# A change to a kernel

A Trainium2 kernel in raw Bass. Each change is traced through the code before it is run; then its result is given, and at the end why.

## The inputs

From the reference program:

~~~python
kernel_name = 'mk_gnn_ffn_d1_gnn_r8_df4d04'
~~~

The reference program's inputs, by name, type and shape:

~~~text
x: float32 [12500, 256]
src: int32 [200000]
dst: int32 [200000]
L0_gnn_W1: float32 [256, 256]
L0_gnn_b1: float32 [256]
L0_gnn_W2: float32 [256, 256]
L0_gnn_b2: float32 [256]
L0_gnn_W3: float32 [256, 256]
L0_gnn_b3: float32 [256]
L0_ffn_W_gat: float32 [256, 16]
L0_ffn_att_src: float32 [4, 4]
L0_ffn_att_dst: float32 [4, 4]
L0_ffn_b_gat: float32 [16]
L0_ffn_ln_gamma: float32 [16]
L0_ffn_ln_beta: float32 [16]
L0_ffn_W1: float32 [4, 256, 512]
L0_ffn_b1: float32 [4, 512]
L0_ffn_W2: float32 [4, 512, 256]
L0_ffn_b2: float32 [4, 256]
L0_ffn_edge_index: int32 [2, 131072]
~~~

## The kernel

This version passes the check below. Parts that the changes do not touch are left out, as marked.

~~~python
from contextlib import ExitStack
import concourse.bass as bass
from concourse import mybir
ALU = mybir.AluOpType
ACT = mybir.ActivationFunctionType
F32 = mybir.dt.float32
BF16 = mybir.dt.bfloat16
I32 = mybir.dt.int32
AX = mybir.AxisListType
P = 128
U = 16
# ... lines 12 to 18 stand in the diff
class Chain:
    def __init__(self, eng, sem):
        self.eng, self.sem, self.n = eng, sem, 0
    def __call__(self, ins):
# ... lines 23 to 25 left out
def build(nc, x, src, dst, gnn_w, gnn_b, w_gat, att_src, att_dst, b_gat, ln_gamma, ln_beta,
          ew1, eb1, ew2, eb2, edges2, out):
    N, D = x.shape
    NB = -(-N // P)
    TAIL = N - (NB - 1) * P
    KD = D // P
    NE, _, HID = ew1.shape
    KH = HID // P
    HE = w_gat.shape[1]
    NH = HE // NE
    GW = HE + 2 * NH
# ... lines 37 to 43 stand in the diff
    PAIRS = NB // 2
    assert 4 * LAPS * U + sum(LAST) == C1 and max(LAST) <= U and len(LAST) <= 4 and 0 < REST1 <= C1
    assert E2 == P * COLS2 and COLS2 == 1024
    assert NB % 2 == 0 and N < 1 << SRC_BITS
    table = nc.dram_tensor("feature_table", (NB * P, D), F32).ap()
    gat_table = nc.dram_tensor("attention_table", (NB * P, GW), F32).ap()
# ... lines 50 to 56 stand in the diff
    with ExitStack() as ctx:
        def sb(name, shape, dt=F32):
            return ctx.enter_context(nc.sbuf_tensor(name, shape, dt))
# ... lines 60 to 73 left out
        ps = ctx.enter_context(nc.psum_tensor("ps", [P, 8, 512], F32))
        acc = sb("acc", [P, NB * D])
        iota = sb("iota", [P, P])
        ident = sb("ident", [P, P])
        lower = sb("lower", [P, P])
        ones = sb("ones", [P, P])
        zeros = sb("zeros", [P, P])
# ... lines 81 to 88 stand in the diff
        dinv = sb("dinv", [P, NB])
        onehot = sb("onehot", [P, 2, U, P])
        work = sb("work", [P, 2 * U * D])
        stats = sb("stats", [P, NB, 6])
        mv = sb("mv", [P, NB, 2])
        rstd = sb("rstd", [P, NB])
        eps = sb("eps", [P, 1])
        gw_sb = sb("gw_sb", [P, 3, KD, D])
# ... lines 97 to 130 left out
        s_c, s_iota = sem("constants_ready"), sem("iota_done")
        s_w = sem("weights_loaded")
        with nc.Block() as block:
            @block.gpsimd
            def _(pool):
# ... lines 136 to 143 left out
                nc.gpsimd.memset(lower[:], 1.0).then_inc(s_iota, 1)
# ... lines 145 to 147 left out
                nc.gpsimd.affine_select(out=lower[:], in_=lower[:], compare_op=ALU.is_gt, fill=0.0,
                                        base=0, pattern=[[1, P]], channel_multiplier=-1).then_inc(s_c, 1)
            @block.sync
            def _(sp):
                for i in range(3):
                    sp.dma_start(gw_sb[:, i], gnn_w[i].rearrange("(k p) n -> p k n", p=P)).then_inc(s_w, 16)
                    sp.dma_start(gb_sb[:, i], gnn_b[i].rearrange("(a n) -> a n", a=1).broadcast_to([P, D])).then_inc(s_w, 16)
                sp.dma_start(wg_sb[:, :, 0:HE], w_gat.rearrange("(k p) n -> p k n", p=P)).then_inc(s_w, 16)
                for i, v in enumerate((att_src.rearrange("h e -> (h e)"), att_dst.rearrange("h e -> (h e)"),
                                       b_gat, ln_gamma, ln_beta)):
                    sp.dma_start(row16[:, i], v.rearrange("(a n) -> a n", a=1).broadcast_to([P, HE])).then_inc(s_w, 16)
# ... lines 159 to 165 left out
        def make_hots(dve, rows, halves, lo16, hi16, s_made, s_free, loops, ahead, beside):
            lo, hi = hot_tiles(rows)
            dve.sem_inc(s_free, 2)
            per = halves // loops
            assert per * loops == halves and per % 2 == 0
            for c in range(loops):
                ahead(c)
                with dve.Fori(c * per // 2, (c + 1) * per // 2) as g:
                    for a in range(2):
                        dve.wait_ge(s_free, g * 2 + (a + 1))
# ... lines 176 to 178 left out
                        nc.vector.tensor_tensor(hi[a], iota_rep[0:rows, 0:NB],
                                                hi16[0:rows, at].unsqueeze(1).broadcast_to([rows, NB, U]),
                                                ALU.is_equal).then_inc(s_made, 1)
                        beside(g * 2 + a)
        def count_hots(pe, rows, halves, to, s_made, s_free, s_done):
            lo, hi = hot_tiles(rows)
            nc.tensor.matmul(to, ident[:], zeros[:, 0:NB], start=True, stop=False)
            with pe.Fori(0, halves // 2) as g:
                for a in range(2):
                    pe.wait_ge(s_made, g * 2 + (a + 1))
                    for k in range(U):
                        mm = nc.tensor.matmul(to, lo[a][:, :, k], hi[a][:, :, k], start=False, stop=False)
                    mm.then_inc(s_free, 1)
            nc.tensor.matmul(to, ident[:], zeros[:, 0:NB], start=False, stop=True).then_inc(s_done, 1)
# ... lines 193 to 214 left out
        def sort_keys(dve, link, keys, C, upper, bits, flips, t, s_turn, s_back, first=0):
# ... lines 216 to 251 left out
        def turn_keys(pe, keys, C, s_turn, s_back, first=0):
# ... lines 253 to 258 left out
            for k in range(7):
                for side, steps in ((0, k + 1), (1, depth)):
                    turned += 1
                    pe.wait_ge(s_turn, turned)
                    for j in range(C // P):
                        mm = nc.tensor.transpose(flat[side][:, j * P:(j + 1) * P], a[:, j * P:(j + 1) * P], ident[:])
# ... lines 265 to 267 left out
        class SecondGraph:
            def __init__(self):
                C = COLS2
                at = [P * U // 2, 0]
                def area(n, dt=F32, of=0):
                    home = (work[:], HG[:].rearrange("p b f -> p (b f)"))[of]
                    a = home[:, at[of]:at[of] + n]
                    at[of] += n
                    assert at[of] <= (2 * U * D, NB * GW)[of]
                    return a.bitcast(dt) if dt != F32 else a
# ... lines 278 to 291 left out
            def begin(self):
# ... lines 293 to 297 left out
            def on_sync(self, sp):
                sp.dma_start(self.dst_i, edges2[1].rearrange("(p c) -> p c", p=P)).then_inc(self.s_in, 16)
                sp.dma_start(self.src_i, edges2[0].rearrange("(p c) -> p c", p=P)).then_inc(self.s_in, 16)
                sp.dma_start(first_dram[0:E2].rearrange("(p a b) f -> p a (b f)", p=P, a=32),
                             zeros[:].unsqueeze(1).broadcast_to([P, 32, P])).then_inc(self.s_z, 16)
                sp.dma_start(run_dram[E2:E2 + P], zeros[:, 0:RW]).then_inc(self.s_z, 16)
            def on_tensor(self, pe):
# ... lines 305 to 307 left out
                nc.tensor.matmul(ps[:, 4, 0:1], self.down, self.one[5], start=True, stop=True).then_inc(self.s_shd, 1)
                pe.wait_ge(self.s_sh, 2)
                nc.tensor.matmul(ps[:, 4, 1:2], self.up, self.one[1], start=True, stop=True).then_inc(self.s_shd, 1)
                pe.wait_ge(self.s_cc, 1)
                nc.tensor.matmul(ps[:, 6, 0:NB], ones[:], self.cnt, start=True, stop=True)
                nc.tensor.matmul(ps[:, 6, NB:2 * NB], lower[:], self.cnt, start=True, stop=True).then_inc(self.s_pre, 1)
            def on_vector(self, dve):
                C = COLS2
                link = Chain(dve, self.s_d)
                dst_i, src_i, tmp_i, dst_f, firsts, column = (
                    self.dst_i, self.src_i, self.tmp_i, self.dst_f, self.firsts, self.column)
                lo16, hi16, down, up, t, dump = self.lo16, self.hi16, self.down, self.up, self.t, self.dump
                cnt, tot, incl, base, begin, has = self.cnt, self.tot, self.incl, self.base, self.first_of, self.has
# ... lines 321 to 340 left out
                for h in range(C // U):
# ... lines 342 to 346 left out
                    nc.vector.tensor_tensor(hi[h % 2], iota_rep[0:P, 0:NB],
                                            hi16[:, at].unsqueeze(1).broadcast_to([P, NB, U]),
                                            ALU.is_equal).then_inc(self.s_hot, 1)
# ... lines 350 to 364 left out
                prev, cont, nxt, nof, firstf, last, fixable, tt0, tt1, tt2, tt3, _ = self.one
# ... lines 366 to 382 left out
                dve.wait_ge(self.s_shd, 1)
# ... lines 384 to 388 left out
                dve.wait_ge(self.s_shd, 2)
# ... lines 390 to 436 left out
        def order_and_normalise(src_ap, dst_ap):
            at = [P * U // 2]
            def area(n, dt=F32):
                a = work[:, at[0]:at[0] + n]
                at[0] += n
                return a.bitcast(dt) if dt != F32 else a
            C, CK = C1, 2048
            PADDED = -(-C // (2 * U)) * 2 * U
            HALVES = PADDED // U
            assert HALVES == NB
            src_i = idx[0][:]
            dst_i, tmp_i, column = area(C, I32), area(C, I32), area(C)
            rises = dst_f = tmp_i.bitcast(F32)
            keep = keep1[:]
# ... lines 451 to 460 stand in the diff
            free = HG[:].rearrange("p b f -> p (b f)")
            upper = free[:, 0:CK // 2]
            lo16 = idx[1][:, 0:PADDED // 2].bitcast(BF16)
            hi16 = free[:, 0:PADDED // 2].bitcast(BF16)
            assert CK // 2 <= second.column_at and PADDED // 2 <= COLS2
            (s_pad, s_in, s_src, s_d, s_all, s_brk, s_turn, s_back, s_sorted, s_kept, s_keyed, s_hot, s_free, s_cnt, s_cc,
             s_pre, s_sh, s_shd, s_sq, s_z, s_col, s_d2, s_d3, s_st, s_ag, s_sqr, s_ready, s_tw) = (
# ... lines 468 to 478 left out
            with nc.Block() as block:
                @block.sync
                def _(sp):
                    sp.wait_ge(s_pad, 1)
                    most = P - 16
                    def edges(to, v, s_to):
                        for p0, p1 in ((0, most), (most, P - 1)):
                            sp.dma_start(to[p0:p1], v[p0 * C:p1 * C].rearrange("(p c) -> p c", c=C)).then_inc(s_to, 16)
                        sp.dma_start(to[P - 1:P, 0:REST1], v[(P - 1) * C:E1].rearrange("(p c) -> p c", p=1)).then_inc(s_to, 16)
# ... lines 488 to 519 left out
                def _(pe):
                    pe.wait_ge(s_all, 1)
                    nc.tensor.matmul(ps[:, 0, 0:1], ones[:], breaks, start=True, stop=True).then_inc(s_brk, 1)
# ... lines 523 to 526 left out
            with nc.Block() as block:
                @block.sync
                def _(sp):
                    def run():
                        sp.wait_ge(s_sorted, 1)
                        sp.dma_start(key_dram.rearrange("(p c) -> p c", p=P), sorted_in(keys, CK).bitcast(I32)).then_inc(s_kept, 16)
                        sp.wait_ge(s_kept, 16)
                        sp.dma_start(dst_i, key_dram[0:E1P].rearrange("(p c) -> p c", p=P)).then_inc(s_keyed, 16)
# ... lines 535 to 557 left out
            with nc.Block() as block:
                @block.sync
                def _(sp):
# ... lines 561 to 567 stand in the diff
                        end = (c + 1) * PER
                        for s, mine in zip(s_t0, (by_dve, by_act)):
                            sp.wait_ge(s, sum(b < end for b in mine))
# ... lines 571 to 577 stand in the diff
                    link = Chain(dve, s_d3)
                    link(nc.vector.tensor_scalar(tmp_i, dst_i, P - 1, None, ALU.bitwise_and))
                    nc.vector.memset(lo16[:, C:PADDED], float(NO_DST))
                    nc.vector.memset(hi16[:, C:PADDED], float(NO_DST))
# ... lines 582 to 584 left out
                    make_hots(dve, P, HALVES, lo16, hi16, s_hot, s_free, CHUNKS,
                              lambda c: dve.wait_ge(s_xc[c], 32 if c == CHUNKS - 1 else 16),
                              lambda b: nc.vector.bn_stats(stats[:, bass.ds(b, 1)].rearrange("p a s -> p (a s)"),
                                                           acc[:, bass.ds(b * D, D)]).then_inc(s_st, 1))
# ... lines 589 to 601 left out
                        nc.vector.tensor_scalar(acc[:, b * D:(b + 1) * D], acc[:, b * D:(b + 1) * D],
                                                rstd[:, b:b + 1], shift[:, b:b + 1], ALU.mult, ALU.add).then_inc(s_t0[0], 1)
                    nc.vector.memset(down, 0.0)
# ... lines 605 to 636 stand in the diff
                    link(nc.vector.tensor_copy(fix_at[:], tt0))
                    dve.wait_ge(s_pre, 1)
                    link(nc.vector.tensor_copy(tot, ps[:, 6, 0:NB]))
                    link(nc.vector.tensor_tensor_scan(incl, tot, tot, 0.0, ALU.add, ALU.max))
                    link(nc.vector.tensor_tensor(base, incl, tot, ALU.subtract))
                    link(nc.vector.tensor_tensor(begin, base, ps[:, 6, NB:2 * NB], ALU.add))
                    link(nc.vector.tensor_scalar(has, cnt, 1.0, None, ALU.min))
                    link(nc.vector.tensor_tensor(t, begin, cnt, ALU.add))
                    link(nc.vector.tensor_scalar(t, t, -float(E1P + 1), None, ALU.add))
                    link(nc.vector.tensor_tensor(t, t, has, ALU.mult))
                    link(nc.vector.tensor_scalar(t, t, float(E1P), None, ALU.add))
                    link(nc.vector.tensor_copy(take1[:], t))
                @block.tensor
                def _(pe):
                    count_hots(pe, P, HALVES, ps[:, 5, 0:NB], s_hot, s_free, s_cnt)
                    pe.wait_ge(s_cc, 1)
# ... lines 653 to 662 stand in the diff
                    nc.scalar.activation(rstd[:], mv[:, :, 1], ACT.Sqrt, bias=eps[:, 0:1]).then_inc(s_sqr, 1)
                    act.wait_ge(s_cc, 1)
                    nc.scalar.activation(dinv[:], cnt, ACT.Sqrt, bias=ones[:, 0:1]).then_inc(s_sq, 1)
# ... lines 666 to 672 left out
        rows_in = [acc[:, r * wide:(r + 1) * wide].rearrange("p (c f) -> p c f", f=D) for r in range(4)]
        outs = [acc[:, r * wide:(r + 1) * wide].rearrange("p (c f) -> p c f", f=D) for r in (4, 5)]
        outs += [work[:, r * wide:(r + 1) * wide].rearrange("p (c f) -> p c f", f=D) for r in range(2)]
        assert 6 * wide <= NB * D and U * D == 8 * 512
# ... lines 677 to 684 stand in the diff
        def turn_pair(n, r, s_from, s_free, s_to):
            nc.tensor.wait_ge(s_from, n + 1)
            nc.tensor.wait_ge(s_free, n + 1)
            for a in range(2):
                for k in range(KD):
                    mm = nc.tensor.transpose(ps[:, r, (a * KD + k) * P:(a * KD + k + 1) * P],
                                             zst[:, r, a, k * P:(k + 1) * P], ident[:])
            mm.then_inc(s_to, 1)
        s_row = [ctx.enter_context(nc.semaphore(f"rows_in{r}")) for r in range(4)]
        s_node = [ctx.enter_context(nc.semaphore(f"node_sums_in{r}")) for r in range(4)]
        s_fixin, s_fixo = ctx.enter_context(nc.semaphore("gnn_fix_rows_in")), ctx.enter_context(nc.semaphore("gnn_fix_rows_out"))
        def layer(l):
            last = l == 2
            if l == 0:
                second.begin()
            sums_out = outs[0:2] if l == 0 else outs
            S = len(sums_out)
            HELD = 8 if l == 0 else U
            FREE = HELD // 4
# ... lines 704 to 706 left out
            s_out = [sem(f"sums_out{r}" + n_) for r in range(S)]
            s_stg, s_tick, s_c, s_free = (sem(c + n_) for c in (
                "indices_staged", "pool_tick", "columns_summed", "four_copied"))
            s_carry, s_fixd = sem("carries" + n_), sem("fix_done" + n_)
            s_self = [sem(f"own_rows_in{r}" + n_) for r in range(4)]
            s_z, s_zp, s_zt, s_y, s_v, s_u, s_a, s_o = (sem(c + n_) for c in (
                "added", "transposed", "transposed_copied", "weighted", "biased", "activated", "pair_done", "pair_out"))
            s_xi = [sem(f"x_in{r}" + n_) for r in range(4)]
            s_xt = sem("x_tail_in" + n_)
            tails = [(4 * LAPS + j, j, LAPS, size, 4 * LAPS * U + sum(LAST[:j])) for j, size in enumerate(LAST)]
            groups = lambda size: -(-size // 4)
# ... lines 718 to 740 stand in the diff
                        for r in range(4):
                            copies_of(g * (4 * U) + r * U, r % S, g * (4 // S) + r // S, U)
                            put(g * 4 + (4 + r), r)
                    for r in range(4):
                        copies_of((LAPS - 1) * 4 * U + r * U, r % S, (LAPS - 1) * (4 // S) + r // S, U)
                    for m, r, uses, size, c in tails:
                        copies_of(c, m % S, m // S, size)
                    act.sem_inc(s_zt, 4)
                    act.sem_inc(s_u, 4)
                    def turned(n, r):
                        act.wait_ge(s_zp, n + 5)
                        act.wait_ge(s_y, n + 1)
                        nc.scalar.copy(flat2(zt[:, r]), ps[:, r]).then_inc(s_zt, 1)
# ... lines 754 to 756 left out
                    def keep(n, r):
# ... lines 758 to 763 left out
                    skewed(act, PAIRS, (0, turned), *([] if last else [(4, activate), (5, keep)]), period=4)
                @block.gpsimd
                def _(pool):
                    pool.sem_inc(s_c, 4 * U)
                    def gather(m, r):
                        pool.wait_ge(s_stg, m + 1)
# ... lines 770 to 800 stand in the diff
                        for b in (2 * n, 2 * n + 1):
                            nc.gpsimd.indirect_dma_start(
                                out=acc[:, b * D:(b + 1) * D], out_offset=None, in_=sums_dram,
                                in_offset=bass.IndirectOffsetOnAxis(ap=take1[:, b:b + 1], axis=0)).then_inc(s_node[n % 4], 16)
                @block.tensor
                def _(pe):
                    if l == 0:
                        second.on_tensor(pe)
# ... lines 809 to 815 stand in the diff
                        for a in range(2):
                            for k in range(KD):
                                mm = nc.tensor.transpose(ps[:, r, (a * KD + k) * P:(a * KD + k + 1) * P],
                                                         zst[:, r, a, k * P:(k + 1) * P], ident[:])
                        mm.then_inc(s_zp, 1)
                    def weigh(n, r):
                        pe.wait_ge(s_zt, n + 5)
                        pe.wait_ge(s_v, n + 1)
                        for a in range(2):
                            for k in range(KD):
                                mm = nc.tensor.matmul(ps[:, 4 + r, a * D:(a + 1) * D], zt[:, r, a, k * P:(k + 1) * P],
                                                      gw_sb[:, l, k], start=(k == 0), stop=(k == KD - 1),
                                                      skip_group_check=True)
                        mm.then_inc(s_y, 1)
# ... lines 830 to 838 stand in the diff
                            if k % HELD_BY == 0:
                                for j in range(k // 4, min(k + HELD_BY, size + 3) // 4):
                                    before_it = held_by[j % FREE]
# ... lines 842 to 859 stand in the diff
                        dve.wait_ge(s_zp, n + 1)
                        dve.wait_ge(s_node[r], n * 8 + (node_base[r] + 32 - 8 * r))
                        dve.wait_ge(s_self[r], n * 4 + (16 - 4 * r))
                        nc.vector.tensor_tensor(flat2(zst[:, r]), acc[:, bass.ds(n * 2 * D, 2 * D)], flat2(selfs[:, r]),
                                                ALU.add).then_inc(s_z, 1)
# ... lines 865 to 872 left out
                    def keep(n, r):
# ... lines 874 to 879 left out
                    def moments_of(n, r):
                        dve.wait_ge(s_a, n + 5)
                        for a in range(2):
                            b = n * 2 + a
                            nc.vector.bn_stats(stats[:, bass.ds(b, 1)].rearrange("p a s -> p (a s)"),
                                               acc[:, bass.ds(b * D, D)])
                    skewed(dve, PAIRS, (0, add), (3, bias), *([(4, keep), (5, moments_of)] if last else []), period=4)
                @block.sync
                def _(sp):
                    if l == 0:
                        second.on_sync(sp)
                    for r in range(S):
# ... lines 892 to 905 stand in the diff
                            hold(sp, s_z, n - 3)
                        sp.dma_start(selfs[:, r], table[bass.ds(n * 2 * P, 2 * P)].rearrange("(a p) f -> p a f", p=P)).then_inc(s_self[r], 16)
                    def load_x(n, r):
# ... lines 909 to 916 left out
                        sp.dma_start(xin[:, r], x[bass.ds(n * 2 * P, 2 * P)].rearrange("(a p) f -> p a f", p=P)).then_inc(s_xi[r], 16)
                    def store(n, r):
                        hold(sp, s_a, n + 5)
                        sp.dma_start(dest[bass.ds(n * 2 * P, 2 * P)].rearrange("(a p) f -> p a f", p=P),
                                     acc[:, bass.ds(n * 2 * D, 2 * D)].rearrange("p (a f) -> p a f", a=2)).then_inc(s_o, 16)
                    if last:
                        for r in range(S):
                            sp.wait_ge(s_out[r], chunks_out[r])
                    skewed(sp, PAIRS, (0, own), *([(1, load_x)] if last else []), (9, store), period=4)
                    sp.wait_ge(s_o, 16 * PAIRS)
                    if l == 0:
                        sp.wait_ge(second.s_z, 32)
# ... lines 929 to 946 left out
        with nc.Block() as block:
# ... lines 948 to 974 left out
            def _(pool):
                for n in range(PAIRS):
                    pool.wait_ge(s_hc, n + 3)
                    for b in (2 * n, 2 * n + 1):
                        nc.gpsimd.indirect_dma_start(
                            out=first_dram, out_offset=bass.IndirectOffsetOnAxis(ap=put_at[:, b:b + 1], axis=0),
                            in_=HG[:, b, CH:GW], in_offset=None).then_inc(s_put, 16)
                pool.wait_ge(s_put, 16 * NB)
            @block.scalar
            def _(act):
# ... lines 985 to 987 left out
                def turned(n, r):
# ... lines 989 to 991 left out
                    nc.scalar.copy(flat2(zt[:, r]), ps[:, r]).then_inc(s_xt, 1)
                skewed(act, PAIRS, (0, turned))
            @block.tensor
            def _(pe):
# ... lines 996 to 998 left out
                def heads(n, r):
                    pe.wait_ge(s_xt, n + 3)
                    pe.wait_ge(s_hc, n + 1)
                    for a in range(2):
                        for k in range(KD):
                            mm = nc.tensor.matmul(ps[:, 2 + r, a * GW:(a + 1) * GW], zt[:, r, a, k * P:(k + 1) * P],
                                                  wg_sb[:, k], start=(k == 0), stop=(k == KD - 1), skip_group_check=True)
                    mm.then_inc(s_h, 1)
                skewed(pe, PAIRS, (2, heads), (0, lambda n, r: turn_pair(n, r, s_xn, s_xt, s_xp)))
            @block.sync
            def _(sp):
# ... lines 1010 to 1014 left out
                sp.dma_start(b2.rearrange("p e n -> p (e n)"), eb2.rearrange("(a e) n -> a (e n)", a=1).broadcast_to([P, NE * D])).then_inc(s_ew, 16)
                def store(n, r):
                    hold(sp, s_xt, n + 3)
                    sp.dma_start(xnt_dram[bass.ds(n * 2, 2)].rearrange("a p f -> p a f"), zt[:, r]).then_inc(s_xo[r], 16)
# ... lines 1019 to 1026 left out
        CC = P
        NC = COLS2 // CC
        at = [0]
        def area(*shape):
            n = 1
            for d in shape:
                n *= d
            a = acc[:, at[0]:at[0] + n]
            at[0] += n
            names = "abcd"[:len(shape)]
            return a.rearrange(f"p ({' '.join(names)}) -> p {' '.join(names)}", **dict(zip(names[1:], shape[1:])))
# ... lines 1038 to 1045 left out
        tails = area(3, CH)
        ends_m, ends_s = area(P + 1), area(P + 1)
        ends_e, ends_x, ends_t = area(2, P), area(P), area(P)
        fix, fixed = stats_flat[:, 0:RW], stats_flat[:, RW:2 * RW]
# ... lines 1050 to 1053 left out
        SPANS = ((0, 6), (6, 17), (17, 32), (32, PAIRS))
# ... lines 1055 to 1077 left out
        both = free[:, o:o + 2 * NB * NH].rearrange("p (w b h) -> p w b h", w=2, b=NB)
# ... lines 1079 to 1098 left out
        s_out = [sem(f"chunk_out{r}") for r in range(2)]
# ... lines 1100 to 1108 left out
        s_tail, s_tailt, s_ende, s_endt, s_fixd, s_fixe, s_fixo = (sem(c) for c in (
            "tails_ready", "tails_turned", "ends_scores", "ends_exps", "ends_turned", "fix_scores", "fix_exps"))
        s_end2, s_fixed = sem("ends_to_turn"), sem("fix_done")
        s_c = sem("edge_chain")
# ... lines 1113 to 1118 left out
        with nc.Block() as block:
            @block.gpsimd
            def _(pool):
                nc.gpsimd.indirect_dma_start(
                    out=first_lead, out_offset=None, in_=gat_table,
                    in_offset=bass.IndirectOffsetOnAxis(ap=lead[:, 0:1], axis=0)).then_inc(s_lead, 16)
                for i in range(NC):
                    if i >= 2:
                        pool.wait_ge(s_took, i - 1)
                    for c in range(CC):
                        nc.gpsimd.indirect_dma_start(
                            out=rows[:, i % 2, c], out_offset=None, in_=gat_table,
                            in_offset=bass.IndirectOffsetOnAxis(ap=idx[1][:, i * CC + c:i * CC + c + 1], axis=0),
# ... lines 1132 to 1134 left out
                nc.gpsimd.indirect_dma_start(
                    out=fix, out_offset=None, in_=run_dram,
                    in_offset=bass.IndirectOffsetOnAxis(ap=lead[:, 1:2], axis=0)).then_inc(s_fixrow, 16)
# ... lines 1138 to 1142 left out
                for b in range(NB):
                    nc.gpsimd.indirect_dma_start(
                        out=node_rows[:, b], out_offset=None, in_=run_dram,
                        in_offset=bass.IndirectOffsetOnAxis(ap=take_at[:, b:b + 1], axis=0)).then_inc(s_node[group_of(b // 2)], 16)
# ... lines 1147 to 1190 left out
            def _(pe):
                def down(g, x):
                    pe.wait_ge(s_gl, g * NE + (x + 3))
                    pe.wait_ge(s_yc, g * NE + (x + 1))
                    for a in range(2):
                        to = ps[:, 4 + x % 2, a * D:(a + 1) * D]
                        for m in range(KH):
                            mm = nc.tensor.matmul(to, hid[:, x % 2, m, a * P:(a + 1) * P], w2[:, x, m],
                                                  start=(m == 0), stop=(m == KH - 1), skip_group_check=True)
                    mm.then_inc(s_dn, 1)
                def body(g, r, uses, before_last=lambda: None):
                    pe.wait_ge(s_xt[r], uses * 16)
                    for x in range(NE):
                        pe.wait_ge(s_gl, g * NE + (x + 1))
                        for m in range(KH):
                            for k in range(KD):
                                mm = nc.tensor.matmul(
# ... lines 1208 to 1218 left out
                def turn_tails():
                    pe.wait_ge(s_tail, 1)
                    for j in range(3):
                        mm = nc.tensor.transpose(ps[0:CH, 6, j * P:(j + 1) * P], tails[:, j], ident[:])
# ... lines 1223 to 1550 left out
~~~

## The check

Each version is built for the chip and then run in the instruction-level simulator with its race detector on. The run must end, and the outputs must be finite and agree with the reference within bounds. A version can fail by a data race, a semaphore race, a deadlock, NaN or inf, wrong values, a read of memory that it has not written, or a refusal by the build. The simulator fills memory that was never written with NaN and refuses most reads of bytes that still belong to an earlier tile.

## Change 1, to the kernel above

~~~diff
--- before.py
+++ after.py
@@ -12,7 +12,7 @@
 SRC_BITS = 14
 NO_DST = 255
 LAPS = 24
-LAST = (16, 8, 3)
+LAST = (16, 8, 4)
 BIG = -3.0e38
 KEY_BASE = 1 << 30
 EPS = 1e-5
@@ -37,7 +37,8 @@
     RW = HE + 2 * NH
     CH = HE + NH
     E1, E2 = src.shape[0], edges2.shape[1]
-    C1 = -(-E1 // P)
+    H1 = -(-E1 // (2 * P))
+    C1 = 2 * H1
     E1P = P * C1
     REST1 = E1 - (P - 1) * C1
     COLS2 = E2 // P
@@ -50,7 +51,7 @@
     x1_dram = nc.dram_tensor("x_after_gnn", (NB * P, D), F32).ap()
     xnt_dram = nc.dram_tensor("x_normed_t", (NB, P, KD * P), F32).ap()
     key_dram = nc.dram_tensor("sorted_keys", (P * 2048,), I32).ap()
-    sums_dram = nc.dram_tensor("running_features_of_edges", (E1P + 2 * P, D), F32).ap()
+    sums_dram = nc.dram_tensor("running_features_of_edges", (E1P + 3 * P, D), F32).ap()
     first_dram = nc.dram_tensor("target_scores_at_first_edges", (E2 + NB * P, NH), F32).ap()
     run_dram = nc.dram_tensor("running_sums_of_edges", (E2 + P, RW), F32).ap()
     y_dram = nc.dram_tensor("expert_rows", (NB * P, NE, D), F32).ap()
@@ -81,8 +82,8 @@
         part = sb("partition_number", [P, 1])
         idx = [sb("idx1", [P, C1], I32), sb("idx2", [P, COLS2], I32)]
         keep1 = sb("keep_within_node", [P, C1])
-        carry_from = sb("carry_from_partition", [P, P])
-        fix_at = sb("row_of_leading_run", [P, 1], I32)
+        carry_from = sb("carry_from_run_to_run", [P, 2, 2, P])
+        fix_at = sb("rows_of_leading_runs", [P, 2], I32)
         take1 = sb("last_edge_of_gnn_node", [P, NB], I32)
         staged = sb("staged_indices", [P, 4, U], I32)
         unsorted_i = sb("unsorted_flag", [P, 1], I32)
@@ -451,10 +452,11 @@
             follow_i = area(1, I32)
             pi, bits_i = area(1, I32), area(8, I32)
             bits, flips, t2 = area(8), area(8), area(2)
-            down, up, heads = area(P), area(P), area(P)
+            down, up, heads, lower_or_same = area(P), area(P), [area(P), area(P)], area(P)
             cnt, tot, incl, base, begin, has, t, shift = (area(NB) for _ in range(8))
-            one = [area(1) for _ in range(11)]
-            prev, cont, nxt, nof, firstf, last, fixable, tt0, tt1, breaks, whole = one
+            prev, cont, nxt, nof, firstf, last, fixable, tt0, tt1, whole = (area(2) for _ in range(10))
+            breaks = area(1)
+            by_run = lambda v: v.rearrange("p (h c) -> p h c", h=2)
             assert at[0] <= second.dump_at
             spare = onehot[:].rearrange("p a u m -> p (a u m)")
             keys = [spare[:, j * CK:(j + 1) * CK] for j in range(2)]
@@ -561,7 +563,7 @@
                     for c in range(1, CHUNKS):
                         load_x(sp, c)
                     sp.dma_start(acc[0:TAIL, (NB - 1) * D:NB * D], x[(NB - 1) * P:N]).then_inc(s_xc[CHUNKS - 1], 16)
-                    for j in range(2):
+                    for j in range(3):
                         sp.dma_start(sums_dram[E1P + j * P:E1P + (j + 1) * P].rearrange("p (a f) -> p a f", f=P),
                                      zeros[:].unsqueeze(1).broadcast_to([P, D // P, P])).then_inc(s_z, 16)
                     for c in range(CHUNKS):
@@ -571,7 +573,7 @@
                         at = slice(c * PER * P, (c + 1) * PER * P)
                         sp.dma_start(table[at].rearrange("(b p) f -> p b f", p=P),
                                      acc[:, c * PER * D:(c + 1) * PER * D].rearrange("p (b f) -> p b f", f=D)).then_inc(s_tw, 16)
-                    sp.wait_ge(s_z, 32)
+                    sp.wait_ge(s_z, 48)
                     sp.wait_ge(s_tw, 16 * CHUNKS)
                 @block.vector
                 def _(dve):
@@ -605,32 +607,45 @@
                     link(nc.vector.memset(up, 0.0))
                     nc.vector.tensor_copy(down[:, 1:P], ident[:, 0:P - 1])
                     nc.vector.tensor_copy(up[:, 0:P - 1], ident[:, 1:P])
+                    nc.vector.tensor_tensor(lower_or_same, lower[:], ident[:], ALU.add)
                     link(nc.vector.tensor_copy(dst_f, dst_i))
-                    nc.vector.tensor_copy(heads, dst_f[:, 0:1].broadcast_to([P, P]))
-                    nc.vector.tensor_copy(begin[:, 0:1], dst_f[:, 0:1])
-                    nc.vector.tensor_copy(begin[:, 1:2], dst_f[:, C - 1:C])
-                    nc.vector.tensor_scalar(last, dst_f[:, C - 1:C], 1.0, None, ALU.add)
-                    nc.vector.memset(keep[:, 0:1], 0.0)
-                    link(nc.vector.tensor_tensor(keep[:, 1:C], dst_f[:, 1:C], dst_f[:, 0:C - 1], ALU.is_equal))
+                    node, kept, number = by_run(dst_f), by_run(keep), by_run(column)
+                    first_node, last_node = begin[:, 0:2], begin[:, 2:4]
+                    for h in range(2):
+                        nc.vector.tensor_copy(heads[h], node[:, h, 0:1].broadcast_to([P, P]))
+                        nc.vector.tensor_copy(first_node[:, h:h + 1], node[:, h, 0:1])
+                        nc.vector.tensor_copy(last_node[:, h:h + 1], node[:, h, H1 - 1:H1])
+                        nc.vector.tensor_scalar(last[:, h:h + 1], node[:, h, H1 - 1:H1], 1.0, None, ALU.add)
+                        nc.vector.memset(kept[:, h, 0:1], 0.0)
+                    link(nc.vector.tensor_tensor(kept[:, :, 1:H1], node[:, :, 1:H1], node[:, :, 0:H1 - 1], ALU.is_equal))
                     dve.sem_inc(s_sh, 1)
-                    link(nc.vector.tensor_reduce(nof, keep[:, 1:C], AX.X, ALU.min))
-                    link(nc.vector.scalar_tensor_tensor(dst_f[:, 1:C], keep[:, 1:C], 2.0 * C, column[:, 1:C],
+                    link(nc.vector.tensor_reduce(nof, kept[:, :, 1:H1], AX.X, ALU.min))
+                    link(nc.vector.scalar_tensor_tensor(node[:, :, 1:H1], kept[:, :, 1:H1], 2.0 * C, number[:, :, 1:H1],
                                                         ALU.mult, ALU.add))
-                    link(nc.vector.tensor_reduce(firstf, dst_f[:, 1:C], AX.X, ALU.min))
-                    nc.vector.tensor_scalar(tt0, firstf, -1.0, float(C - 1), ALU.add, ALU.min)
+                    link(nc.vector.tensor_reduce(firstf, node[:, :, 1:H1], AX.X, ALU.min))
+                    for h in range(2):
+                        nc.vector.tensor_scalar(tt0[:, h:h + 1], firstf[:, h:h + 1], -1.0, float((h + 1) * H1 - 1),
+                                                ALU.add, ALU.min)
                     dve.wait_ge(s_shd, 1)
-                    link(nc.vector.tensor_copy(prev, ps[:, 4, 0:1]))
-                    link(nc.vector.scalar_tensor_tensor(carry_from[:], ps[:, 3, 0:P], begin[:, 1:2], lower[:], ALU.is_equal, ALU.mult))
+                    nc.vector.tensor_copy(prev[:, 1:2], last[:, 0:1])
+                    link(nc.vector.tensor_copy(prev[:, 0:1], ps[:, 4, 0:1]))
+                    for of in range(2):
+                        for to in range(2):
+                            earlier = lower_or_same if (of, to) == (0, 1) else lower[:]
+                            nc.vector.scalar_tensor_tensor(carry_from[:, of, to], ps[:, 3, to * P:(to + 1) * P],
+                                                           last_node[:, of:of + 1], earlier, ALU.is_equal, ALU.mult)
                     link(nc.vector.tensor_scalar(tt1, prev, -1.0, None, ALU.add))
-                    link(nc.vector.tensor_tensor(cont, begin[:, 0:1], tt1, ALU.is_equal))
+                    link(nc.vector.tensor_tensor(cont, first_node, tt1, ALU.is_equal))
                     dve.sem_inc(s_sh, 1)
+                    nc.vector.tensor_copy(nxt[:, 0:1], cont[:, 1:2])
                     dve.wait_ge(s_shd, 2)
-                    link(nc.vector.tensor_copy(nxt, ps[:, 4, 1:2]))
+                    link(nc.vector.tensor_copy(nxt[:, 1:2], ps[:, 4, 1:2]))
                     link(nc.vector.tensor_tensor(whole, nof, nxt, ALU.mult))
                     link(nc.vector.tensor_scalar(whole, whole, -1.0, 1.0, ALU.mult, ALU.add))
                     link(nc.vector.tensor_tensor(fixable, cont, whole, ALU.mult))
-                    link(nc.vector.scalar_tensor_tensor(tt0, part[:], float(C), tt0, ALU.mult, ALU.add))
-                    link(nc.vector.tensor_scalar(tt1, part[:], float(E1P + P), None, ALU.add))
+                    link(nc.vector.scalar_tensor_tensor(tt0, part[:].broadcast_to([P, 2]), float(C), tt0, ALU.mult, ALU.add))
+                    nc.vector.tensor_scalar(tt1[:, 0:1], part[:], float(E1P + P), None, ALU.add)
+                    link(nc.vector.tensor_scalar(tt1[:, 1:2], part[:], float(E1P + 2 * P), None, ALU.add))
                     link(nc.vector.tensor_tensor(tt0, tt0, tt1, ALU.subtract))
                     link(nc.vector.tensor_tensor(tt0, tt0, fixable, ALU.mult))
                     link(nc.vector.tensor_tensor(tt0, tt0, tt1, ALU.add))
@@ -653,10 +668,11 @@
                     nc.tensor.matmul(ps[:, 6, 0:NB], ones[:], cnt, start=True, stop=True)
                     nc.tensor.matmul(ps[:, 6, NB:2 * NB], lower[:], cnt, start=True, stop=True).then_inc(s_pre, 1)
                     pe.wait_ge(s_sh, 1)
-                    nc.tensor.transpose(ps[:, 3, 0:P], heads, ident[:])
-                    nc.tensor.matmul(ps[:, 4, 0:1], down, last, start=True, stop=True).then_inc(s_shd, 1)
+                    for h in range(2):
+                        nc.tensor.transpose(ps[:, 3, h * P:(h + 1) * P], heads[h], ident[:])
+                    nc.tensor.matmul(ps[:, 4, 0:1], down, last[:, 1:2], start=True, stop=True).then_inc(s_shd, 1)
                     pe.wait_ge(s_sh, 2)
-                    nc.tensor.matmul(ps[:, 4, 1:2], up, cont, start=True, stop=True).then_inc(s_shd, 1)
+                    nc.tensor.matmul(ps[:, 4, 1:2], up, cont[:, 0:1], start=True, stop=True).then_inc(s_shd, 1)
                 @block.scalar
                 def _(act):
                     act.wait_ge(s_ag, 1)
@@ -677,8 +693,12 @@
         state = [ps[:, k // 2, (k % 2) * D:(k % 2 + 1) * D] for k in range(U)]
         spare = onehot[:].rearrange("p a u m -> p (a u m)")
         selfs = spare[:, 0:4 * 2 * D].rearrange("p (r a f) -> p r a f", r=4, a=2)
-        fix, fixed = spare[:, 8 * D:9 * D], spare[:, 9 * D:10 * D]
-        sums_rows = sums_dram[0:E1P].rearrange("(p c) f -> p c f", p=P)
+        fix, fixed = spare[:, 8 * D:10 * D], spare[:, 10 * D:12 * D]
+        sums_rows = sums_dram[0:E1P].rearrange("(p h c) f -> p h c f", p=P, h=2)
+        W = U // 2
+        sources = idx[0][:].rearrange("p (h c) -> p h c", h=2)
+        keeps = keep1[:].rearrange("p (h c) -> p h c", h=2)
+        assert all(size % 4 == 0 for size in LAST)
         pairs4 = [work[:, j * 8 * D:(j + 1) * 8 * D].rearrange("p (r a f) -> p r a f", r=4, a=2) for j in range(4)]
         zst, zt = (work[:, (j + 6) * 4 * D:(j + 7) * 4 * D].rearrange("p (r a f) -> p r a f", r=2, a=2) for j in range(2))
         flat2 = lambda v: v.rearrange("p a f -> p (a f)")
@@ -718,23 +738,24 @@
             copies = 4 * 4 * LAPS + sum(groups(size) for size in LAST)
             row_base = [l * 16 * (U * LAPS + sum(t[3] for t in tails if t[1] == r)) for r in range(4)]
             node_base = [l * 32 * len(range(r, PAIRS, 4)) for r in range(4)]
-            final = sums_out[tails[-1][0] % S][:, LAST[-1] - 1]
+            finals = [sums_out[tails[-1][0] % S][:, (h + 1) * LAST[-1] // 2 - 1] for h in range(2)]
             chunks_out = [16 * (1 + len(range(r, 4 * LAPS + len(LAST), S))) for r in range(S)]
             with nc.Block() as block:
                 @block.scalar
                 def _(act):
                     act.sem_inc(s_free, FREE)
                     def put(m, r):
-                        nc.scalar.copy(staged[:, r], idx[0][:, bass.ds(m * U, U)]).then_inc(s_stg, 1)
+                        nc.scalar.copy(staged[:, r].rearrange("p (h c) -> p h c", h=2), sources[:, :, bass.ds(m * W, W)]).then_inc(s_stg, 1)
                     def copies_of(begun, slot, uses, size):
                         for j in range(groups(size)):
                             w = min(4, size - 4 * j)
-                            act.wait_ge(s_c, begun + (4 * U + 2 + 4 * j + w - (size == LAST[-1] and j == groups(size) - 1)))
+                            act.wait_ge(s_c, begun + (4 * U + 3 + 4 * j + w - 2 * (size == LAST[-1] and j == groups(size) - 1)))
                             if j == 0:
                                 act.wait_ge(s_out[slot], uses * 16 + 16)
                             b = 2 * (j % FREE)
-                            nc.scalar.copy(sums_out[slot][:, 4 * j:4 * j + w].rearrange("p c f -> p (c f)"),
-                                           ps[:, b:b + 2].rearrange("p a f -> p (a f)")[:, 0:w * D]).then_inc(s_free, 1)
+                            to = sums_out[slot][:, 0:size].rearrange("p (h c) f -> p c h f", h=2)
+                            nc.scalar.copy(to[:, 2 * j:2 * j + 2],
+                                           ps[:, b:b + 2].rearrange("p c (h f) -> p c h f", h=2)).then_inc(s_free, 1)
                     for m in range(4):
                         put(m, m)
                     with act.Fori(0, LAPS - 1) as g:
@@ -770,31 +791,35 @@
                         pool.sem_inc(s_tick, 1)
                         pool.wait_ge(s_c, m * U + (U + 1))
                         pool.sem_inc(s_tick, 1)
-                        for k in range(U):
-                            nc.gpsimd.indirect_dma_start(
-                                out=rows_in[r][:, k], out_offset=None, in_=table,
-                                in_offset=bass.IndirectOffsetOnAxis(ap=staged[:, r, k:k + 1], axis=0),
-                            ).then_inc(s_row[r], 16)
+                        for j in range(W):
+                            for k in (j, W + j):
+                                nc.gpsimd.indirect_dma_start(
+                                    out=rows_in[r][:, k], out_offset=None, in_=table,
+                                    in_offset=bass.IndirectOffsetOnAxis(ap=staged[:, r, k:k + 1], axis=0),
+                                ).then_inc(s_row[r], 16)
                     with pool.Fori(0, LAPS) as g:
                         for r in range(4):
                             gather(g * 4 + r, r)
                     for m, r, uses, size, c in tails:
                         pool.wait_ge(s_c, m * U + (U + 1))
-                        for k in range(size):
-                            nc.gpsimd.indirect_dma_start(
-                                out=rows_in[r][:, k], out_offset=None, in_=table,
-                                in_offset=bass.IndirectOffsetOnAxis(ap=idx[0][:, c + k:c + k + 1], axis=0),
-                            ).then_inc(s_row[r], 16)
+                        for j in range(size // 2):
+                            for h in range(2):
+                                nc.gpsimd.indirect_dma_start(
+                                    out=rows_in[r][:, h * size // 2 + j], out_offset=None, in_=table,
+                                    in_offset=bass.IndirectOffsetOnAxis(ap=sources[:, h, c // 2 + j:c // 2 + j + 1], axis=0),
+                                ).then_inc(s_row[r], 16)
                     for r in range(S):
                         pool.wait_ge(s_out[r], chunks_out[r])
-                    nc.gpsimd.indirect_dma_start(
-                        out=fix, out_offset=None, in_=sums_dram,
-                        in_offset=bass.IndirectOffsetOnAxis(ap=fix_at[:, 0:1], axis=0)).then_inc(s_fixin, 16)
+                    for h in range(2):
+                        nc.gpsimd.indirect_dma_start(
+                            out=fix[:, h * D:(h + 1) * D], out_offset=None, in_=sums_dram,
+                            in_offset=bass.IndirectOffsetOnAxis(ap=fix_at[:, h:h + 1], axis=0)).then_inc(s_fixin, 16)
                     pool.wait_ge(s_fixd, 1)
-                    nc.gpsimd.indirect_dma_start(
-                        out=sums_dram, out_offset=bass.IndirectOffsetOnAxis(ap=fix_at[:, 0:1], axis=0),
-                        in_=fixed, in_offset=None).then_inc(s_fixo, 16)
-                    pool.wait_ge(s_fixo, 16 * (l + 1))
+                    for h in range(2):
+                        nc.gpsimd.indirect_dma_start(
+                            out=sums_dram, out_offset=bass.IndirectOffsetOnAxis(ap=fix_at[:, h:h + 1], axis=0),
+                            in_=fixed[:, h * D:(h + 1) * D], in_offset=None).then_inc(s_fixo, 16)
+                    pool.wait_ge(s_fixo, 32 * (l + 1))
                     for n in range(PAIRS):
                         if n >= 4:
                             pool.wait_ge(s_node[n % 4], node_base[n % 4] + 32 * (n // 4))
@@ -809,7 +834,11 @@
                     pe.sem_inc(s_zp, 4)
                     pe.sem_inc(s_y, 4)
                     pe.wait_ge(s_free, FREE + copies)
-                    nc.tensor.matmul(ps[:, 0, 0:D], carry_from[:], final, start=True, stop=True).then_inc(s_carry, 1)
+                    for to in range(2):
+                        for of in range(2):
+                            mm = nc.tensor.matmul(ps[:, 0, to * D:(to + 1) * D], carry_from[:, of, to], finals[of],
+                                                  start=(of == 0), stop=(of == 1), skip_group_check=True)
+                    mm.then_inc(s_carry, 1)
                     def turn(n, r):
                         pe.wait_ge(s_z, n + 1)
                         pe.wait_ge(s_zt, n + 1)
@@ -830,9 +859,9 @@
                     skewed(pe, PAIRS, (2, weigh), (0, turn), period=4)
                 @block.vector
                 def _(dve):
-                    nc.vector.memset(state[HELD - 1], 0.0).then_inc(s_c, 1)
+                    nc.vector.memset(ps[:, HELD // 2 - 1], 0.0).then_inc(s_c, 1)
                     between = second.on_vector(dve) if l == 0 else iter(())
-                    before, begun, held_by = HELD - 1, 0, [0] * FREE
+                    before, begun, held_by = HELD, 0, [0] * FREE
                     for m, r, uses, size, c in [(m, m % 4, m // 4, U, m * U) for m in range(4 * LAPS)] + tails:
                         dve.wait_ge(s_row[r], uses * (16 * U) + (row_base[r] + 16 * size))
                         for k in range(size):
@@ -842,18 +871,20 @@
                                     begun += 1
                                     held_by[j % FREE] = begun
                                 dve.wait_ge(s_free, FREE + before_it)
-                            dve.wait_ge(s_c, 4 * U + c + k + 1)
+                            j, h = k // 2, k % 2
+                            dve.wait_ge(s_c, 4 * U + max(c + k, 1))
                             nc.vector.scalar_tensor_tensor(
-                                state[k % HELD], state[(k - 1) % HELD if k else before], keep1[:, c + k:c + k + 1], rows_in[r][:, k],
+                                state[k % HELD], state[(k if k >= 2 else before + k) - 2 & HELD - 1],
+                                keeps[:, h, c // 2 + j:c // 2 + j + 1], rows_in[r][:, h * size // 2 + j],
                                 ALU.mult, ALU.add).then_inc(s_c, 1)
                             if k % 4 == 3:
                                 next(between, None)
-                        before = (size - 1) % HELD
+                        before = size
                     for _ in between:
                         pass
                     dve.wait_ge(s_carry, 1)
-                    dve.wait_ge(s_fixin, 16 * (l + 1))
-                    nc.vector.tensor_tensor(fixed, ps[:, 0, 0:D], fix, ALU.add).then_inc(s_fixd, 1)
+                    dve.wait_ge(s_fixin, 32 * (l + 1))
+                    nc.vector.tensor_tensor(fixed, ps[:, 0], fix, ALU.add).then_inc(s_fixd, 1)
                     dve.sem_inc(s_v, 4)
                     dve.sem_inc(s_a, 4)
                     def add(n, r):
@@ -892,14 +923,15 @@
                         sp.sem_inc(s_out[r], 16)
                     def out_chunk(slot, size, c, done):
                         hold(sp, s_free, done)
-                        sp.dma_start(sums_rows[:, bass.ds(c, size)], sums_out[slot][:, 0:size]).then_inc(s_out[slot], 16)
+                        sp.dma_start(sums_rows[:, :, bass.ds(c, size // 2)],
+                                     sums_out[slot][:, 0:size].rearrange("p (h c) f -> p h c f", h=2)).then_inc(s_out[slot], 16)
                     with sp.Fori(0, LAPS) as g:
                         for r in range(4):
-                            out_chunk(r % S, U, g * (4 * U) + r * U, g * 16 + (r * 4 + 4 + FREE))
+                            out_chunk(r % S, U, g * (4 * W) + r * W, g * 16 + (r * 4 + 4 + FREE))
                     done = FREE + 16 * LAPS
                     for m, r, uses, size, c in tails:
                         done += groups(size)
-                        out_chunk(m % S, size, c, done)
+                        out_chunk(m % S, size, c // 2, done)
                     dest = x1_dram if last else table
                     def own(n, r):
                         if not (isinstance(n, int) and n < 4):
~~~

### Trace

1. Inventory, in diff order.
 - `LAST` becomes (16, 8, 4) and `C1 = 2 * H1`.
 - `sums_dram` gains P rows, zeroed by a third DMA, with `s_z` at 48.
 - `carry_from` becomes [P,2,2,P] and `fix_at` [P,2].
 - The work areas `heads`, `lower_or_same` and the two-column scalars grow.
 - The leading-run vector code now works per half. PE writes banks 3 and 4.
 - `fix`/`fixed` become 2D wide. `sources`, `keeps` and `W` are new.
 - ACT's `put`/`copies_of`, the Pool gathers and fix DMAs, the PE carry matmuls, the DVE scan and SP's `out_chunk` change; `s_c`, `s_fixin` and `s_fixo` thresholds move.

2. Sizes. `U * D == 8 * 512` gives D = 256. The old assert fixes C1 = 4·24·16 + 27 = 1563, so E1 lies in (199936, 200064]. Then H1 = 782 and C1 = 1564 = 1536 + 28, so the assert holds. For E1 = 200000, REST1 = 200000 − 127·1564 = 1372, which is positive. PADDED is 1568 and HALVES 98, both as before.

3. Does everything fit? `carry_from` adds 1536 bytes per partition; the full SBUF total cannot be formed. The work areas grow by about 270 floats: 256 for two P-wide areas, 3 for C, 10 for scalars. From printed areas the end lies near 7200 of 8192. `assert at[0] <= second.dump_at` depends on left-out lines, so it stays an open risk. `fixed` ends at 12D = 3072 floats of `onehot`'s 4096.

4. Leading-run logic. `node[:, h, 0:1]` fills `heads[h]`, and the transpose puts first(q, h) at `ps[p, 3, h*P+q]`. `lower[p,q]` is 1 for q > p. Pair (of=0, to=1) also needs q = p, and `lower_or_same` supplies it. The other three pairs need strict order. With `carry_from` as lhsT, output q sums over all earlier runs p ending in q's first node, which is the wanted carry. The vector instructions have one PSUM tensor each, which is legal.

5. Does the end row come out right? `number` keeps partition-local indices; a run without a break gives at least 2C and is clipped to `(h+1)*H1-1`. Adding `part*C` matches the `(p h c)` layout. `prev[:,1]` is `last[:,0]`, already +1, and the −1 removes it. `nxt[:,0]` is `cont[:,1]`, and `nxt[:,1]` comes through `up`. Unfixable rows go to E1P+P+p or E1P+2P+p, both below E1P+3P and both zeroed before `wait_ge(s_z, 48)`. Row E1P, used by `take1`, stays zero.

6. Unlinked writes include `lower_or_same`, `heads`, `last`, `tt0` and the `carry_from` entries. Each is followed by a linked vector instruction before its reader. `link(... kept ...)` stands before `sem_inc(s_sh, 1)`, and the linked `tt1` and `cont` follow the `carry_from` writes. `Chain`'s body is left out; its use with unlinked predecessors, such as `down`, is unchanged. `begin[:, 0:4]` is rewritten only after `cont`.

7. Scan states. `(x) - 2 & HELD - 1` parses as (x−2)&(HELD−1). With HELD = 8, columns 0 and 1 read states 6 and 7, both in bank 3, which `memset(ps[:, HELD // 2 - 1])` zeroes. Column 2 reads 0 and column 9 reads 7. After size 16, `before` = 16 gives 6 and 7 (14 and 15 for HELD = 16). After size 8 it gives 6 and 7. Even k is half 0 and odd k half 1 throughout.

8. Is distance two covered by the wait? Pool adds 64 and the memset 1. Column i waits 64+max(i,1). Column 0 and column 1 wait 65, so the memset is complete. Column 2 waits 66, so column 0 is complete. Column 1563 waits 1627 = 65+1562, so columns through 1561 are complete. The possible in-flight column i−1 writes a different state and reads i−3. No bytes collide with column i.

9. ACT against DVE. The group at `begun`=0, j=0 waits 64+3+4 = 71, six columns complete: columns 4 and 5, the last readers of states 2 and 3, have finished. Later columns touch banks 2 and 3 (banks 2 to 7 with HELD = 16) until `s_free` permits reuse. The final group waits 64+3+1560+4−2 = 1629 = 65+1564, exactly the total. Only size 4 equals `LAST[-1]`, so no other group gets the −2.

10. Does waiting for two columns beyond deadlock? `HELD_BY` is left out. The old one-column lookahead already forbids waiting on the immediately preceding group at a group's first column. So with HELD = 8 DVE waits for group g−2, whose copy needs two columns of g−1, already issued. With HELD = 16 and an 8-wide step, groups g−4 and g−3 need two columns of g−2 at most. At the tail, m=98 needs group 0 of m=97, met by k=5 of m=97. The cycle does not close.

11. Indices and gathers. `staged` holds 8 sources of each half; the row for (h,j) lands at h·8+j and DVE reads `h * size // 2 + j`. For m=98, c//2 = 780, j is 0 or 1, and H1 = 782, so the access stays inside. `s_row` advances 16·size per chunk as waited. `gather(4)` waits 81 = 65+16, so chunk 0 has been consumed. For m=98 it waits 1585 = 65+1520, the end of chunk 94. Interleaved completion of the gathers does not matter because DVE waits for the whole chunk.

12. Copy out. Source banks b, b+1 split as (c, h, f), and destination `to[:, 2*j:2*j+2]` has the same [P,2,2,256] shape. Size 4 stays in bounds. SP writes [P,2,size/2,D] at c = g·32+r·8, the tails at 768, 776 and 780. `done` counts four groups per chunk, and the tail groups are 4+2+1 as before.

13. Carry. `finals` are rows 1 and 3 of the last slot, 98 % S. PE waits `FREE + copies`, hence all scans and copies are done. The `to=1` matmul with start clears bank 0's bits, but the Trainium skill's PSUM page says bits are cleared and not data; the `to=0` group has ended, so its values survive. 2D fp32 is exactly one bank.

14. Fix. Pool waits for every `s_out`, then two gathers raise `s_fixin` by 32 per layer and DVE waits `32 * (l + 1)`. The two scatters name distinct rows, and `wait_ge(s_fixo, 32 * (l + 1))` covers both before the node gathers. The wider buffer starts at 8D, where `selfs` ends. The second graph's hot tiles use `onehot` in layer 0; the drained generator and PE's earlier `on_tensor` precede `fixed`, and the `fix` DMA's ordering against hidden lines is the same kind as at 8D. Left-out lines limit certainty.

15. Weighing. No printed line yields a fault. The riskiest new access is the distance-two read of PSUM states with two columns in flight, closed by `dve.wait_ge(s_c, 4 * U + max(c + k, 1))`, with ACT's `4 * U + 3` beside it. The remaining risk is the hidden space assert and the wider `fix` range. The forecast is a pass.

Verdict before the run: it passes the check (chance of passing: 82 in 100).

### Result

The version passed the check. It also gave the right result on a Trainium2 chip.

## Why change 1 passed

A near version failed with a data race:

~~~text
PsumBankConflict: PSUM bank conflict (core 0): Activation READ(ps) and the earlier DVE READ(ps) both use PSUM bank 1, partitions 0-31, and nothing orders them: the earlier instruction is DVE instruction #442 and engine Activation is only synchronized with DVE instructions through #441.
[cut]
~~~

From that version to this one:

~~~diff
--- before.py
+++ after.py
@@ -750,5 +750,5 @@
                         for j in range(groups(size)):
                             w = min(4, size - 4 * j)
-                            act.wait_ge(s_c, begun + (4 * U + 2 + 4 * j + w - (size == LAST[-1] and j == groups(size) - 1)))
+                            act.wait_ge(s_c, begun + (4 * U + 3 + 4 * j + w - 2 * (size == LAST[-1] and j == groups(size) - 1)))
                             if j == 0:
                                 act.wait_ge(s_out[slot], uses * 16 + 16)
~~~

Each of the two interleaved runs now reads its sum two columns back: `state[(k if k >= 2 else before + k) - 2 & HELD - 1]`. States 2 and 3 fill bank 1, and their last scan readers are columns 4 and 5. ACT's first copy reads banks 0 and 1, so column 5 must have finished.

`s_c` is 65 plus the number of finished columns. `4 * U + 3 + 4 * j + w` gives 71 for the first group: columns 0 to 5 are complete. The near version's `4 * U + 2` gives 70, which leaves column 5 free to read state 3 while ACT reads bank 1. The message reports exactly such a pair, Activation READ and DVE READ in bank 1, with ACT synchronized one DVE instruction short. That #442 is column 5 or its counterpart in a later group is likely; the message does not say.

In the kernel before the change the distance was one, so column 4 was the last reader of state 3 and `+ 2` sufficed. The last group waits for 1629 in both versions, all 1564 columns.

The rule comes from the message and the PSUM page: two engines may not touch one bank and quadrant together, even when both only read.

The trace in hindsight. The forecast was right. Step 9 decided it, with the wait of 71 and columns 4 and 5 named as last readers of states 2 and 3. It spoke of states, and left unsaid that two reads of one bank already conflict. Step 15 put DVE's own wait first and ACT's only "beside it", though the near version failed at ACT's. Step 3's left-out `dump_at` bound, step 6's `Chain` body, step 10's `HELD_BY` and step 14's hot tiles in `onehot` rested on lines not printed or a guess. The build and simulator run settle the space assert, the deadlock doubt and, for the simulator, the ordering around `fix`; the chip run gave the right result.

To carry over. When a recurrence in PSUM changes from one slot back to two, recount which later instruction last reads each bank, and check that every other engine's wait on that bank covers it, even where both sides only read.
